# A change to a kernel

A Trainium2 kernel in raw Bass for eight cores. Each change is traced through the code before it is run; then its result is given, and at the end why.

## The kernel

This version passes the check below. Parts that the changes do not touch are left out, as marked.

~~~python
from contextlib import ExitStack
import numpy as np
import concourse.bass as bass
from concourse import mybir
F32 = mybir.dt.float32
F32R = mybir.dt.float32r
BF16 = mybir.dt.bfloat16
I32 = mybir.dt.int32
U32 = mybir.dt.uint32
ALU = mybir.AluOpType
ACT = mybir.ActivationFunctionType
AX = mybir.AxisListType
P = 128
B = 8
S = 256
D = 256
NT = S // P
NF = D // P
H = 16
DH = D // H
G = P // (2 * DH)
NE = 8
FE = 1024
EPS = 1e-5
SCALE = DH ** -0.5
# ... lines 26 to 36 left out
UNITS = ["L0s", "L0c", "L0f1", "L0f2", "L1e", "L1ef", "L1s", "L1c", "L1df", "L2s", "L2c"] + \
# ... lines 38 to 67 left out
for _n, _k in [(n, NF) for n in COLS] + [("L0_xattn_ffn_b1", 8), ("L3_xattn_ffn_b1", 8),
                                         ("experts", NE * FE // P), ("router_w", NF * NE), ("router_b", NE),
                                         ("iota", NE), ("key_ones", 1), ("query_ones", 1), ("even", 1), ("odd", 1), ("heads", 2 * 2 * G), ("ident", P),
                                         ("blocks", LB)]:
    COFF[_n] = _o
# ... lines 73 to 90 stand in the diff
    "L1df": dict(front=12, turned=3),
    "L3f": dict(front=14, turned=4),
    "start": 10,
    "Experts": dict(front=18, turned=4, logits=6),
# ... lines 95 to 99 left out
        self.sem, self.base = sem, base
    def at(self, k):
        return self.sem, self.base + k
class Core:
# ... lines 104 to 123 left out
        self.hi = [sb(f"w_hi{i}", [P, UNIT], F32R) for i in range(HI_SLOTS)]
        self.rows = [sb(f"rows{i}", [P, MAXROWS, D]) for i in range(ROW_SLOTS)]
        self.cols = sb("cols", [P, NCOLS])
        self.sel = sb("sel", [P, 4, G, P], F32R)
# ... lines 128 to 132 left out
        self.exps, self.big = two_kinds("exps_sb", [P, 4 * UNIT])
        tile = lambda i: self.big[:, i * UNIT:(i + 1) * UNIT]
        self.qx = tile(0).rearrange("p (f g s) -> p f g s", f=NF, g=G)
        self.kx = [x.rearrange("p (f g s) -> p f g s", f=NF, g=G) for x in (tile(1), sb("kx_odd", [P, UNIT], F32R)[:, :])]
# ... lines 137 to 142 left out
        self.qh = sb("qh", [P, NF, S], F32R)
        self.ql = sb("ql", [P, NF, S], F32R)
        self.kh = sb("kh", [P, NF, S], F32R)
        self.kl = sb("kl", [P, NF, S], F32R)
        self.xh, self.xl = self.qh, self.ql
        self.vx = sb("vx", [P, NT, NF * G, 2, 2 * DH])
# ... lines 149 to 159 left out
        self.key_bias = sb("key_bias", [P, NT])
        self.key_row = sb("key_row", [1, S + P], F32R)
# ... lines 162 to 169 left out
        self.psum = ctx.enter_context(nc.psum_tensor("psum", [P, 8, 512], F32))
# ... lines 171 to 179 left out
    def keep_warm(self, pe, n, bank):
        for _ in range(n):
            pe.matmul(self.psum[:, bank, :], self.ident_bf[:, :], self.still,
                      start=True, stop=True)
# ... lines 184 to 188 left out
    def bank(self, i, a=2):
        return self.psum[:, i, :].rearrange("p (a n) -> p a n", a=a)
# ... lines 191 to 195 left out
    def unit(self, name):
        return self.ring[UINDEX[name] % RING]
    def unit_ready(self, name):
        i = UINDEX[name]
        return self.unit_in[i % RING].sem, 16 * (i // RING + 1)
# ... lines 201 to 205 left out
class Turn:
    BANKS = 0, 2
    def __init__(self, c, src, ready, out, ln=None, by_tile=True, takes=1):
        self.c, self.src, self.ready, self.out, self.ln = c, src, ready, out, ln
        self.behind = [NT - 1 - t if by_tile else 0 for t in range(NT)]
        self.turned = c.mark("turned", NF)
        self.taken_a = c.mark("turn_taken_act", takes)
        self.taken_v = c.mark("turn_taken_dve", takes)
    def tensor(self, pe):
        c = self.c
        ready, last = self.ready
        pe.wait_ge(*self.taken_a.at(0))
        pe.wait_ge(*self.taken_v.at(0))
        for t in range(NT):
            pe.wait_ge(ready, last - self.behind[t])
            for f in range(NF):
                m = pe.transpose(c.psum[:, self.BANKS[f], t * P:(t + 1) * P], self.src[:, t, f * P:(f + 1) * P], c.ident)
                if t == NT - 1:
                    m.then_inc(self.turned.sem, 1)
# ... lines 225 to 240 left out
    def done(self, eng):
        eng.wait_ge(*self.taken_a.at(1))
        eng.wait_ge(*self.taken_v.at(1))
class SplitTurn(Turn):
    def __init__(self, c, src, ready, ln=None):
        super().__init__(c, src, ready, c.xT, ln, takes=1 if ln else 0)
        self.hi_a, self.hi_v = c.mark("turn_hi_act", 1 if ln else NF), c.mark("turn_hi_dve", 1 if ln else 0)
        self.lo = c.mark("turn_lo", NF)
    def scalar(self, a):
# ... lines 250 to 256 left out
        for f in range(NF):
            a.wait_ge(*self.turned.at(f + 1))
            a.activation(c.xh[:, f, :], c.half(self.BANKS[f]), ACT.Copy).then_inc(self.hi_a.sem, 1)
    def vector(self, v):
        c = self.c
        if self.ln:
            v.wait_ge(*self.turned.at(NF))
# ... lines 264 to 266 left out
        for f in range(NF):
# ... lines 268 to 271 left out
            v.tensor_tensor(c.xl[:, f, :], self.out[:, f, :] if self.ln else c.half(self.BANKS[f]),
                            c.xh[:, f, :].bitcast(F32), ALU.subtract).then_inc(self.lo.sem, 1)
# ... lines 274 to 276 left out
    def done(self, pe):
        pe.wait_ge(*self.lo.at(NF))
class Rstd:
# ... lines 280 to 285 left out
    def stats_of(self, v, t, src):
        v.bn_stats(self.c.stats[:, t, :], src).then_inc(self.stats.sem, 1)
# ... lines 288 to 291 left out
    def scalar(self, a):
        c = self.c
        a.wait_ge(*self.mv.at(NT))
        a.activation(c.lnv[:, :], c.mv[:, :, 1], ACT.Ln, bias=c.eps[:, 0:1]).then_inc(self.lnv.sem, 1)
        a.wait_ge(*self.lnv.at(1))
        a.activation(c.rstd[:, :], c.lnv[:, :], ACT.Exp, scale=-0.5).then_inc(self.rstd.sem, 1)
class Norm:
    def __init__(self, c, src, ready):
        self.c, self.src, self.from_ = c, src, ready
# ... lines 301 to 319 left out
class Finish:
    def __init__(self, c, kind, layer, state, state_ready, bias, g):
        self.c, self.kind, self.layer, self.state, self.from_, self.bias, self.g = c, kind, layer, state, state_ready, bias, g
# ... lines 323 to 339 left out
    def vector(self, v):
# ... lines 341 to 348 left out
        src = out
        if self.kind == "post":
            src = [c.y[:, t, :] for t in range(NT)]
        for t in range(NT):
            v.wait_ge(*self.out_psum.at(t + 1))
            if self.kind == "post":
                v.tensor_tensor(src[t], out[t], c.xb[:, t, :], ALU.add).then_inc(self.yd.sem, 1)
# ... lines 356 to 364 left out
        for t in range(NT):
            last = c.row(self.layer, self.g + 1) if self.kind == "post" else c.xb[:, t, :]
# ... lines 367 to 376 left out
def project_tokens(c, pe, out, w, off, xT):
    for t in range(NT):
        for k in range(NF):
            a = off + k * D
            m = pe.matmul(out[:, t, :], xT[:, k, t * P:(t + 1) * P], w[:, a:a + D], start=k == 0, stop=k == NF - 1)
# ... lines 382 to 388 stand in the diff
    HALVES = 2
    UNITS = HALVES * NT
# ... lines 391 to 396 stand in the diff
        self.kvT, self.kv_ready = kvT if self.cross else c.xT, kv_ready
        n = self.BLOCKS
        mk = c.mark
        self.q_psum, self.k_psum, self.v_psum = mk("q_psum", NF), mk("k_psum", NF), mk("v_psum", 1)
        self.q_hi, self.q_lo, self.k_hi, self.k_lo = mk("q_hi", NF), mk("q_lo", NF), mk("k_hi", NF), mk("k_lo", NF)
# ... lines 402 to 408 stand in the diff
        self.neg_hi, self.neg_lo = mk("neg_hi", n), mk("neg_lo", n)
        self.neg_rows, self.guards = mk("neg_rows", n), mk("guards", n)
        self.keyed, self.exps = mk("keyed_scores", self.UNITS * n), mk("exps", self.UNITS * n)
        self.pv, self.weighted, self.sums_psum = mk("pv", n), mk("weighted", 1), mk("sums_psum", NF)
# ... lines 413 to 420 left out
        self.fill = None
        self.start = None
        self.next = None
        self.ahead = []
        self.zeros = None
        self.masks = {"self": (c.mask_q, c.mask_k), "causal": (c.causal_q, c.causal_k)}.get(mask)
    def queries_of(self, k):
        return slice(k * P if self.mask == "causal" else 0, S)
    def step(self, engine):
        if self.fill:
            next(self.fill[engine])
    def k_proj(self, pe, f):
        project_features(self.c, pe, self.c.half(self.K_BANK[f]), self.c.unit(self.name), NF * D, D, f, self.kvT
                         ).then_inc(self.k_psum.sem, 1)
# ... lines 435 to 474 stand in the diff
        if mask is not None:
            part = mask[:, tile, :] if self.mask == "self" else mask[:, :]
            at = slice(0, S) if self.mask == "self" else slice(tile * P, (tile + 1) * P)
# ... lines 478 to 487 stand in the diff
        elif n == 0:
            pe.wait_ge(*self.q_lo.at(NF))
            if self.cross:
# ... lines 491 to 501 stand in the diff
        seen = slice(0, (t + 1) * P if self.mask == "causal" else S)
        self.scores_of(pe, out, lambda x: c.qx[:, f, 2 * j + x, t * P:(t + 1) * P], lambda x: c.kx[i][:, f, 2 * j + x, :], mask, t, seen
                       ).then_inc(self.scores.sem, 1)
    def guard_rows(self, pe, b):
        c = self.c
        r = self.guard_row(b)
        pe.wait_ge(*self.guards.at(b))
        pe.wait_ge(*self.neg_lo.at(b + 1))
        for g in range(G):
            for t in range(NT):
                m = pe.transpose(self.guard_psum(b)[:, g, t * P:(t + 1) * P], c.negb[b % 2][:, t, g, :], c.ident_bf[:, :],
                                 tile_position=(0, r))
        m.then_inc(self.neg_rows.sem, 1)
    def guard_row(self, b):
        return HALF * self.block(b)[1] + GUARD
# ... lines 517 to 544 stand in the diff
        for g in range(G):
            q = self.queries_of(k)
            m = pe.matmul(self.pv_psum(b, 2 * DH * g)[:, q], c.vx[:, k, f * G + g, i, :],
                          c.e[b % 2][:, k, g, q], start=k == 0, stop=k == NT - 1, tile_position=(0, 2 * DH * g),
                          skip_group_check=True)
        if k == NT - 1:
            m.then_inc(self.pv.sem, 1)
    def pv_psum(self, b, row=None):
        rows = slice(0, P) if row is None else slice(row, row + 2 * DH)
# ... lines 554 to 557 left out
    def sums(self, pe, f, i):
        c = self.c
        if f == 0 and i == 0:
            pe.wait_ge(*self.weighted_even.at(1))
            pe.wait_ge(*self.picked.at(1))
        elif f == 0:
            pe.wait_ge(*self.weighted_odd.at(1))
        elif i == 0:
            pe.wait_ge(*self.picked.at(2))
        else:
            pe.wait_ge(*self.weighted.at(1))
        a = COFF["heads"] + i * 2 * G
        for t in range(NT):
            m = pe.matmul(self.sums_at(f)[:, t, i::2], c.pv_sb[:, f, i, t * P:(t + 1) * P], c.cols[:, a + i:a + 2 * G:2],
                          start=True, stop=True)
        if i:
            m.then_inc(self.sums_psum.sem, 1)
    def product(self, pe, f):
# ... lines 576 to 578 left out
        for t in range(NT):
            a = 3 * NF * D + f * D
            m = pe.matmul(c.half(2 * t), c.on[:, f, t * P:(t + 1) * P], w[:, a:a + D], start=f == 0, stop=f == NF - 1,
                          skip_group_check=True)
# ... lines 583 to 586 left out
    def spread_reciprocals(self, pe, f):
        c = self.c
        pe.wait_ge(*self.rcp_spread.at(f + 1))
        for t in range(NT):
            m = pe.matmul(c.psum[:, self.PV_BANK + f, S + t * P:S + (t + 1) * P],
                          c.rcp[:, f, t * P:(t + 1) * P], c.ident, start=True, stop=True)
        m.then_inc(self.rcp_psum.sem, 1)
    def context_keys(self, pe, f):
# ... lines 595 to 611 stand in the diff
            self.q_proj(pe, f)
            if not self.cross:
                self.k_proj(pe, f)
        if self.start:
# ... lines 616 to 710 stand in the diff
        a.wait_ge(*self.k_psum.at(f + 1))
        a.activation(c.kh[:, f, :], c.half(self.K_BANK[f]), ACT.Identity, bias=c.col(self.bk, f)).then_inc(self.k_hi.sem, 1)
    def q_split(self, a, f):
        c = self.c
        a.wait_ge(*self.q_psum.at(f + 1))
        a.activation(c.qh[:, f, :], c.half(self.Q_BANK[f]), ACT.Identity, bias=c.col(self.bq, f)).then_inc(self.q_hi.sem, 1)
    def k_stacked(self, a, f, i):
        c = self.c
        n = self.mine(f, self.cross)
        a.wait_ge(*self.k_sel.at(2 * f + n // 2))
        h = self.half(i)
        a.activation(c.kx[i][h, f, 0:n, :], self.stack_psum(self.SEL_K[f][0], n)[h], ACT.Identity, bias=c.col("key_ones")[h]
                     ).then_inc(self.kx_a.sem, 1)
    def k_second(self, a):
        c = self.c
        h = self.half(1)
        a.wait_ge(*self.k_sel.at(2))
        a.activation(c.kx[1][h, 0, :, :], self.stack_psum(self.SEL_K[0][0], G)[h], ACT.Identity, bias=c.col("key_ones")[h]
                     ).then_inc(self.kx_a.sem, 1)
    def half(self, i):
        return slice(HALF * i, HALF * (i + 1))
    def q_stacked(self, a, f):
        c = self.c
        n = self.mine(f, False)
        a.wait_ge(*self.q_sel.at(2 * f + n // 2))
        if self.mask == "keys":
            i = a.activation(c.qx[:, f, 0:n, :], self.stack_psum(self.SEL_Q[f][0], n), ACT.Identity, bias=c.col("query_ones"))
        else:
            i = a.activation(c.qx[:, f, 0:n, :], self.stack_psum(self.SEL_Q[f][0], n), ACT.Copy)
        i.then_inc(self.qx_a.sem, 1)
# ... lines 741 to 744 left out
    def scalar(self, a):
# ... lines 746 to 751 left out
        if self.cross:
            self.k_stacked(a, 0, 0)
        for f in range(NF):
            self.q_split(a, f)
            if not self.cross:
                self.k_split(a, f)
# ... lines 758 to 769 stand in the diff
            self.step("scalar")
# ... lines 771 to 787 stand in the diff
        self.fin.scalar(a)
    def take_guards(self, a, b):
        r = self.guard_row(b)
        a.wait_ge(*self.neg_rows.at(b + 1))
        a.activation(self.c.qx[r:r + 3, self.block(b)[0], :, :], self.guard_psum(b), ACT.Copy).then_inc(self.guards.sem, 1)
    def take_weighted(self, a):
        c = self.c
        a.wait_ge(*self.pv.at(self.BLOCKS))
        a.activation(c.pv_sb[:, 1, 1, :], self.pv_psum(self.BLOCKS - 1), ACT.Copy).then_inc(self.weighted.sem, 1)
    def k_rest(self, v, f):
        c = self.c
        v.wait_ge(*self.k_hi.at(f + 1))
        v.scalar_tensor_tensor(c.kl[:, f, :], c.half(self.K_BANK[f]), c.col(self.bk, f), c.kh[:, f, :].bitcast(F32),
                               ALU.add, ALU.subtract).then_inc(self.k_lo.sem, 1)
    def q_rest(self, v, f):
        c = self.c
# ... lines 804 to 819 stand in the diff
        v.wait_ge(*self.k_sel.at(2))
        v.tensor_scalar(c.kx[1][h, 0, :, :], self.stack_psum(self.SEL_K[0][0], G)[h], c.col("key_ones")[h], None, ALU.add
                        ).then_inc(self.kx_v.sem, 1)
    def stacked(self, v):
        c = self.c
        if not self.cross:
            h = self.half(0)
            v.wait_ge(*self.k_sel.at(2))
            v.tensor_scalar(c.kx[0][h, 0, 2:4, :], c.bank(self.SEL_K[0][1])[h], c.col("key_ones")[h], None, ALU.add
                            ).then_inc(self.kx_v.sem, 1)
        v.wait_ge(*self.q_sel.at(2))
# ... lines 831 to 834 left out
        i.then_inc(self.qx_v.sem, 1)
# ... lines 836 to 842 left out
    def take_odd(self, v):
        c = self.c
        v.wait_ge(*self.pv.at(self.BLOCKS - 1))
        v.tensor_copy(c.pv_sb[:, 0, 1, :], self.pv_psum(self.BLOCKS - 2)).then_inc(self.weighted_odd.sem, 1)
    def pick_odd(self, v, f):
        c = self.c
        if f:
            v.wait_ge(*self.weighted.at(1))
        else:
            v.wait_ge(*self.picked.at(1))
        src = c.pv_sb[:, f, 1, :] if f else self.pv_psum(self.BLOCKS - 2)
        v.scalar_tensor_tensor(c.picked[:, f, :], src, c.col("odd"), c.picked[:, f, :], ALU.mult, ALU.add
                               ).then_inc(self.picked.sem, 1)
    def reciprocals(self, v, f):
# ... lines 857 to 860 left out
        v.tensor_copy(c.rcp[:, f, :].rearrange("p (t h d) -> p t h d", t=NT, d=DH),
                      c.rcp_sums[:, f, :, :].unsqueeze(3).broadcast_to([P, NT, 2 * G, DH])).then_inc(self.rcp_spread.sem, 1)
# ... lines 863 to 867 left out
    def normalise(self, v):
        self.take_even(v)
        self.pick_even(v)
        self.take_odd(v)
# ... lines 872 to 896 stand in the diff
        for b in range(self.BLOCKS):
            neg, negb = c.neg[b % 2], c.negb[b % 2]
            for t in range(NT):
                for j in range(self.HALVES):
                    n = self.UNITS * b + self.HALVES * t + j
                    v.wait_ge(*self.scores.at(n + 1))
# ... lines 903 to 911 stand in the diff
            v.wait_ge(*self.neg_hi.at(b + 1))
            v.tensor_tensor(negb[:, :, :, 1], neg[:, :, :], negb[:, :, :, 0], ALU.subtract).then_inc(self.neg_lo.sem, 1)
            self.step("vector")
# ... lines 915 to 922 stand in the diff
        if self.start:
            self.start.double_context(pool)
        pool.wait_ge(*self.maxed.at(1))
        self.fin.gpsimd(pool)
        self.step("gpsimd")
        for layer, *which in self.ahead:
# ... lines 929 to 935 left out
class FeedForward:
    BANKS = (1, 3, 4, 5, 6, 7)
    def __init__(self, c, name, units, hi_slots, hidden, state, state_ready, b1, kind, bias, g, ln=None, full=None):
        self.full = c.hid if full is None else full
        self.hid_hi, self.hid_lo = c.tile(0), c.tile(3)
        self.banks = len(self.BANKS)
        self.place_left = None
        self.fill = None
        self.beside = None
        self.after = None
# ... lines 946 to 951 left out
        self.hi, self.lo = c.mark("hidden_hi", self.n), c.mark("hidden_lo", self.n)
# ... lines 953 to 960 left out
    def split_ahead(self, pool, m):
        c = self.c
        w = c.unit(self.units[m])
        hi, lo = self.weights(m)
        pool.wait_ge(*c.unit_ready(self.units[m]))
        if self.place_left:
            pool.wait_ge(*self.place_left[m])
        for x in range(PIECES):
            if x:
                pool.wait_ge(*self.w_lo.at(PIECES * m + x))
            pool.tensor_copy(hi[:, piece(x)], w[:, piece(x)]).then_inc(self.w_hi.sem, 1)
# ... lines 972 to 976 left out
    def tensor(self, pe):
# ... lines 978 to 986 left out
        for j in range(n):
            if j >= self.banks:
                pe.wait_ge(*self.taken(j - self.banks))
            out = c.half(self.BANKS[j % self.banks])
            columns = [slice(k * self.hidden + j * P, k * self.hidden + (j + 1) * P) for k in range(NF)]
# ... lines 992 to 1005 left out
        for j in range(n):
            if self.after and j == n - 1:
                self.after.turn_context(pe)
            pe.wait_ge(*self.lo.at(j + 1))
# ... lines 1010 to 1016 left out
    def scalar(self, a):
# ... lines 1018 to 1023 left out
        for j in range(self.n):
            a.wait_ge(*self.hid_psum.at(j + 1))
            bias = dict(bias=c.col(self.b1, j)) if self.b1 else {}
            src = c.half(self.BANKS[j % self.banks])
            a.activation(self.hid_hi[:, j, :], src, ACT.Relu, **bias).then_inc(self.hi.sem, 1)
            if j % 2 == 0:
                a.activation(self.full[:, j, :], src, ACT.Relu, **bias).then_inc(self.full_a.sem, 1)
# ... lines 1031 to 1035 left out
    def vector(self, v):
# ... lines 1037 to 1040 left out
        for j in range(self.n):
            if j % 2:
                v.wait_ge(*self.hi.at(j + 1))
                src = c.half(self.BANKS[j % self.banks])
# ... lines 1045 to 1061 left out
class LinearAttention:
# ... lines 1063 to 1066 left out
        self.next = None
        self.turn = Turn(c, state, state_ready, c.xT)
        self.cross = context is not None
# ... lines 1070 to 1077 left out
        self.v_psum, self.vo, self.kv_psum, self.bd = mk(kv + "v_psum", 1), mk(kv + "v", 1), mk(kv + "kv_psum", 1), mk(kv + "blocks", 1)
# ... lines 1079 to 1085 left out
        self.qT, self.kt, self.mT, self.vo_sb, self.bd_sb, self.kvT = c.rcp, c.on, c.y, c.vo, c.bd, c.xT
# ... lines 1087 to 1094 left out
    def v_proj(self, pe):
        project_tokens(self.c, pe, self.c.bank(self.V), self.c.unit(self.name), 2 * NF * D, self.kvT).then_inc(self.v_psum.sem, 1)
# ... lines 1097 to 1113 left out
    def tensor(self, pe):
# ... lines 1115 to 1149 left out
        for f in range(NF):
            pe.wait_ge(*(self.mt_a, self.mt_v)[f].at(1))
            for t in range(NT):
                a = 3 * NF * D + f * D
                m = pe.matmul(c.half(2 * t), self.mT[:, f, t * P:(t + 1) * P], w[:, a:a + D], start=f == 0, stop=f == NF - 1,
                              skip_group_check=True)
# ... lines 1156 to 1227 left out
class ContextNorm:
# ... lines 1229 to 1233 left out
        self.turned, self.taken = c.mark("normed_context_turned", 1), c.mark("normed_context_taken", NF)
# ... lines 1235 to 1242 left out
    def take(self, a):
        c = self.c
        a.wait_ge(*self.turned.at(1))
        for f in range(NF):
            a.activation(c.ctxnT[:, f, :], c.bank(self.BANK)[:, f, :], ACT.Identity, bias=c.col("L2_xattn_ca_kv_ln_b", f),
                         scale=c.col("L2_xattn_ca_kv_ln_g", f)).then_inc(self.taken.sem, 1)
# ... lines 1249 to 1257 left out
        self.psum, self.taken = mk("psum", self.STEPS), mk("taken", self.STEPS)
        self.exp, self.keys, self.queries = mk("exp", 2), mk("keys", 2), mk("queries", 2)
# ... lines 1260 to 1262 left out
        self.xb, self.scaled, self.done = mk("plus_bias", 2), mk("scaled", 2 * NT), mk("done", 2 * NT)
        self.ready = self.done.at(2 * NT)
        self.bank = c.bank(self.BANK)
        self.norm = None
        slot = [c.hid[:, 2 * i:2 * i + 2, :] for i in range(4)]
        self.exps, self.relus, self.kt, self.qT = slot
# ... lines 1269 to 1393 left out
        psum = self.bank.rearrange("p a n -> p (a n)")[:, 0:NF * LB].rearrange("p (f n) -> p f n", f=NF)
# ... lines 1395 to 1463 left out
class Experts:
    NB = FE // P // 2
    BANKS = (3, 4, 5, 1)
    LAST_OUT = 0, 2
    OUT = 6
    AHEAD = HI_SLOTS // 2
    def __init__(self, c, state_ready, ln):
# ... lines 1471 to 1475 left out
        self.lg_psum, self.step, self.top = mk("logits_psum", 1), mk("gate_step", 10), mk("gate_top", 2 * NT)
# ... lines 1477 to 1489 left out
        for e in range(NE):
            c.unit_done[f"E{e}1"], c.unit_done[f"E{e}2"] = self.hid_psum.at(self.NB * (e + 1)), self.out.at(e + 1)
            for m in range(2):
                ahead = e < self.AHEAD
                hi, lo = ("pool", "pool") if ahead else ("act", ("dve", "pool")[m])
# ... lines 1495 to 1497 left out
    def unit(self, e, m):
        c = self.c
        i = UINDEX[f"E{e}{m + 1}"] % RING
        return c.ring[i], c.ring_lo[i], c.hi[(2 * e + m) % HI_SLOTS]
# ... lines 1502 to 1505 left out
    def make_hi(self, eng, copy, e, m):
        c = self.c
        who, n, _, _ = self.plan[e, m]
        w, lo, hi = self.unit(e, m)
# ... lines 1510 to 1512 left out
    def make_lo(self, eng, e, m, at=slice(0, UNIT)):
        who_hi, n_hi, who, n = self.plan[e, m]
        w, lo, hi = self.unit(e, m)
# ... lines 1516 to 1518 left out
    def split_ahead(self, pool, e, m):
        who_hi, n_hi, who_lo, n_lo = self.plan[e, m]
        w, lo, hi = self.unit(e, m)
# ... lines 1522 to 1596 left out
    def scalar(self, a):
# ... lines 1598 to 1605 left out
        for e in range(NE):
            for j in range(self.NB):
# ... lines 1608 to 1610 left out
                for f in (2 * j, 2 * j + 1):
                    a.activation(c.hid[:, f, :], c.bank(self.BANKS[j])[:, f % 2, :], ACT.Gelu,
                                 bias=c.col("experts", e * FE // P + f)).then_inc(self.gelu.sem, 1)
# ... lines 1614 to 1661 left out
        def step(ins):
            n[0] += 1
            ins.then_inc(self.step.sem, 1)
            v.wait_ge(*self.step.at(n[0]))
# ... lines 1666 to 1747 left out
                         d["rows"][ROFF[name]:ROFF[name] + n, :].partition_broadcast(P)).then_inc(sem, 16)
# ... lines 1749 to 1762 left out
                a.dma_start(kr, d["key_row"]).then_inc(mask_in.sem, 16)
# ... lines 1764 to 1768 left out
            def tensor(self, pe):
                pe.wait_ge(*set_up.at(1))
                for _ in range(WARM["start"]):
                    pe.matmul(c.psum[:, 7, :], c.mask_q[:, 0, 0:P], c.mask_k[:, :, :].rearrange("p t s -> p (t s)"), start=True, stop=True)
                pe.wait_ge(*cols_in.at(16))
                pe.wait_ge(*set_up.at(3))
# ... lines 1775 to 1825 left out
        l0s = add(Attention(c, "L0s", x_in.at(16), "L0_xattn_sa_bq", "L0_xattn_sa_bk", "post", 2, mask="self", by_tile=False))
# ... lines 1827 to 1829 left out
        l0s.next, l0s.start = l0c, start
# ... lines 1831 to 1835 left out
        fill = dict.fromkeys(("tensor", "scalar", "vector", "gpsimd"))
        l0s.fill_left, l0c.fill_left = context.taken.at(7), context.taken.at(context.STEPS - 1)
        l0s.values_bank = context.taken.at(2)
        l0s.fill = l0c.fill = l0f.fill = fill
# ... lines 1840 to 1844 left out
        l1s.next = l0f.after = l1c
# ... lines 1846 to 1850 left out
        l2s.next = l2c
# ... lines 1852 to 1856 left out
        l3s.next = l3c
# ... lines 1858 to 1861 left out
        l0s.ahead = [(l0f, 0), (l0f, 1)]
        l2s.ahead = [(moe, 0, 0), (moe, 0, 1)]
        l2c.ahead = [(moe, 1, 0), (moe, 1, 1)]
        l3s.ahead = [(l3f, 0), (l3f, 1)]
# ... lines 1866 to 1973 left out
        mask, keys = a["mask_Bx1xSxS2_if1"][b, 0], a["mask_Bx1x1xS2_if1"][b, 0, 0]
# ... lines 1975 to 1986 left out
~~~

## The check

Each version is built for the chip and then run in the instruction-level simulator with its race detector on. The run must end, and the outputs must be finite and agree with the reference within bounds. A version can fail by a data race, a semaphore race, a deadlock, NaN or inf, wrong values, a read of memory that it has not written, or a refusal by the build. The simulator fills memory that was never written with NaN and refuses most reads of bytes that still belong to an earlier tile.

## Change 1, to the kernel above

~~~diff
--- before.py
+++ after.py
@@ -73,18 +73,12 @@
     _o += _k
 NCOLS = _o
 WARM = {
-    "L0s": dict(front=0, turned=14, split=1, evac=2, guards=4, rows2=1, rows3=0, loop_start=0, columns=0, loop=0, weighted=2,
-                sums=3, spread=3, product=3),
-    "L0c": dict(front=8, turned=3, split=2, evac=1, guards=4, rows2=2, rows3=0, loop_start=0, columns=0, loop=0, weighted=2,
-                sums=3, spread=4, product=3),
-    "L2s": dict(front=24, turned=3, split=1, evac=1, guards=2, rows2=1, rows3=1, loop_start=0, columns=0, loop=1, weighted=2,
-                sums=3, spread=3, product=3),
-    "L2c": dict(front=4, turned=3, split=2, evac=1, guards=3, rows2=1, rows3=1, loop_start=0, columns=0, loop=1, weighted=2,
-                sums=3, spread=4, product=3),
-    "L3s": dict(front=14, turned=3, split=1, evac=1, guards=2, rows2=1, rows3=1, loop_start=0, columns=0, loop=1, weighted=2,
-                sums=3, spread=3, product=3),
-    "L3c": dict(front=4, turned=3, split=2, evac=1, guards=3, rows2=1, rows3=1, loop_start=0, columns=0, loop=1, weighted=2,
-                sums=3, spread=4, product=3),
+    "L0s": dict(front=0, turned=14, rows=3, columns=0, weighted=1, spread=2),
+    "L0c": dict(front=6, turned=0, rows=2, columns=2, weighted=2, spread=2),
+    "L2s": dict(front=20, turned=3, rows=3, columns=0, weighted=1, spread=2),
+    "L2c": dict(front=1, turned=0, rows=2, columns=2, weighted=2, spread=2),
+    "L3s": dict(front=12, turned=3, rows=3, columns=0, weighted=1, spread=2),
+    "L3c": dict(front=1, turned=0, rows=2, columns=2, weighted=2, spread=2),
     "L0f": dict(front=14, turned=3),
     "L1s": dict(front=3, turned=2, queries=2, message=6, product=1),
     "L1c": dict(front=11, turned=3, queries=6, message=6, product=1),
@@ -382,7 +376,6 @@
     return m
 class Attention:
     Q_BANK, K_BANK = (3, 0), (4, 5)
-    SEL_K, SEL_Q = ((6, 7), (4, 5)), ((2, 3), (6, 7))
     ROW_BANKS, GUARD_BANK, COLUMN_BANK, PV_BANK = (0, 1, 2), 3, 4, 6
     LAST_BANK = 1
     BLOCKS = 2 * NF
@@ -391,6 +384,8 @@
     def __init__(self, c, name, state_ready, bq, bk, kind, g, mask=None, ln=None, kvT=None, kv_ready=None, by_tile=True):
         self.c, self.name, self.bq, self.bk, self.mask = c, name, bq, bk, mask
         self.cross = kvT is not None
+        self.SEL_K = (6, 7), ((4, 5) if self.cross else (6, 7))
+        self.SEL_Q = (2, 3), ((6, 7) if self.cross else (4, 5))
         self.V_BANK = 1 if self.cross else self.PV_BANK + 1
         self.norm = Norm(c, c.X, state_ready) if ln else None
         self.turn = Turn(c, c.xn if ln else c.X, self.norm.ready if ln else state_ready, c.xT, ln, by_tile)
@@ -402,7 +397,7 @@
         self.q_sel, self.k_sel = mk("q_stacked", NF * G // 2), mk("k_stacked", NF * G // 2)
         self.qx_a, self.qx_v = mk("qx_act", NF), mk("qx_dve", 1)
         self.kx_a, self.kx_v = mk("kx_act", 3 if self.cross else 4), mk("kx_dve", 1)
-        self.kx_at = {(0, 0): (1, 0), (0, 1): (1, 1), (1, 0): (2, 1), (1, 1): (3, 1)} if self.cross else \
+        self.kx_at = {(0, 0): (1, 0), (0, 1): (0, 1), (1, 0): (2, 1), (1, 1): (3, 1)} if self.cross else \
                      {(0, 0): (1, 1), (0, 1): (2, 1), (1, 0): (3, 1), (1, 1): (4, 1)}
         self.vx = mk("values", 2)
         self.scores, self.maxed = mk("scores", self.UNITS * n), mk("maxed", self.UNITS * n)
@@ -435,40 +430,71 @@
     def q_proj(self, pe, f):
         project_features(self.c, pe, self.c.half(self.Q_BANK[f]), self.c.unit(self.name), 0, D, f, self.c.xT
                          ).then_inc(self.q_psum.sem, 1)
-    def v_proj(self, pe):
-        project_tokens(self.c, pe, self.c.bank(self.V_BANK), self.c.unit(self.name), 2 * NF * D, self.kvT
-                       ).then_inc(self.v_psum.sem, 1)
+    def v_proj(self, pe, t):
+        c = self.c
+        w, out = c.unit(self.name), c.bank(self.V_BANK)
+        for k in range(NF):
+            a = 2 * NF * D + k * D
+            m = pe.matmul(out[:, t, :], self.kvT[:, k, t * P:(t + 1) * P], w[:, a:a + D], start=k == 0, stop=k == NF - 1)
+        if t == NT - 1:
+            m.then_inc(self.v_psum.sem, 1)
+    def own_values(self, pe, t):
+        self.keys_there(pe, 1, 1)
+        pe.wait_ge(*self.c.unit_ready(self.name))
+        if self.fill:
+            pe.wait_ge(*self.values_bank)
+        self.v_proj(pe, t)
     def block(self, b):
         return b % NF, b // NF
     def keys_there(self, pe, f, i):
         a, v = self.kx_at[f, i]
         pe.wait_ge(*self.kx_a.at(a))
         pe.wait_ge(*self.kx_v.at(v))
-    def stack(self, pe, banks, which, hi, lo, f, lo_ready, done, early, mask=None):
-        c = self.c
-        out = lambda g: c.psum[:, banks[g // 2], (g % 2) * S:(g % 2 + 1) * S]
-        def high(g):
-            pe.matmul(out(g), c.sel[:, which, g, :], hi[:, f, :], start=g % 2 == 0, stop=False, skip_group_check=True)
-        for g in range(early):
-            high(g)
-        pe.wait_ge(*lo_ready)
-        for bank in range(G // 2):
-            here = range(2 * bank, 2 * bank + 2)
-            for g in here:
-                if g >= early:
-                    high(g)
-            for g in here:
-                m = pe.matmul(out(g), c.sel[:, which + 1, g, :], lo[:, f, :], start=False, stop=mask is None, skip_group_check=True)
-                if mask is not None:
-                    m = pe.matmul(out(g), mask[:, S:S + P], mask[:, 0:S], start=False, stop=True, skip_group_check=True)
-            m.then_inc(done.sem, 1)
+    def stack_psum_of(self, banks, g):
+        return self.c.psum[:, banks[g // 2], (g % 2) * S:(g % 2 + 1) * S]
+    def stack_high(self, pe, banks, which, hi, f, gs):
+        for g in gs:
+            pe.matmul(self.stack_psum_of(banks, g), self.c.sel[:, which, g, :], hi[:, f, :], start=g % 2 == 0, stop=False, skip_group_check=True)
+    def stack_low(self, pe, banks, which, lo, f, gs, done, mask=None):
+        for g in gs:
+            out = self.stack_psum_of(banks, g)
+            m = pe.matmul(out, self.c.sel[:, which + 1, g, :], lo[:, f, :], start=False, stop=mask is None, skip_group_check=True)
+            if mask is not None:
+                m = pe.matmul(out, mask[:, S:S + P], mask[:, 0:S], start=False, stop=True, skip_group_check=True)
+            if g % 2:
+                m.then_inc(done.sem, 1)
     def stack_k(self, pe, f):
-        pe.wait_ge(*self.k_hi.at(NF if f else 1))
-        mask = self.c.key_row[0:1, :] if self.mask == "keys" else None
-        self.stack(pe, self.SEL_K[f], 2, self.c.kh, self.c.kl, f, self.k_lo.at(NF if f else 1), self.k_sel, 0 if f else G, mask)
-    def stack_q(self, pe, f):
-        pe.wait_ge(*self.q_hi.at(f + 1))
-        self.stack(pe, self.SEL_Q[f], 0, self.c.qh, self.c.ql, f, self.q_lo.at(f + 1), self.q_sel, G if f else G // 2)
+        c = self.c
+        mask = c.key_row[0:1, :] if self.mask == "keys" else None
+        pe.wait_ge(*self.k_hi.at(f + 1))
+        if f and self.cross:
+            pe.wait_ge(*self.k_lo.at(NF))
+        elif f:
+            self.keys_there(pe, 0, 0)
+            self.keys_there(pe, 0, 1)
+        self.stack_high(pe, self.SEL_K[f], 2, c.kh, f, range(G))
+        pe.wait_ge(*self.k_lo.at(f + 1))
+        self.stack_low(pe, self.SEL_K[f], 2, c.kl, f, range(G), self.k_sel, mask)
+    def first_queries(self, pe):
+        c = self.c
+        first, rest = range(G // 2), range(G // 2, G)
+        pe.wait_ge(*self.q_hi.at(1))
+        self.stack_high(pe, self.SEL_Q[0], 0, c.qh, 0, first)
+        pe.wait_ge(*self.q_lo.at(1))
+        self.stack_low(pe, self.SEL_Q[0], 0, c.ql, 0, first, self.q_sel)
+        self.stack_high(pe, self.SEL_Q[0], 0, c.qh, 0, rest)
+        self.stack_low(pe, self.SEL_Q[0], 0, c.ql, 0, rest, self.q_sel)
+    def second_queries_high(self, pe):
+        if self.cross:
+            self.keys_there(pe, 0, 0)
+            self.keys_there(pe, 0, 1)
+        else:
+            pe.wait_ge(*self.k_lo.at(NF))
+        pe.wait_ge(*self.q_hi.at(NF))
+        self.stack_high(pe, self.SEL_Q[1], 0, self.c.qh, 1, range(G))
+    def second_queries_low(self, pe):
+        pe.wait_ge(*self.q_lo.at(NF))
+        self.stack_low(pe, self.SEL_Q[1], 0, self.c.ql, 1, range(G), self.q_sel)
     def scores_of(self, pe, out, lhs, rhs, mask, tile, seen):
         for x in range(2):
             m = pe.matmul(out[:, x, seen], lhs(x), rhs(x)[:, seen], start=x == 0, stop=mask is None, skip_group_check=True)
@@ -478,10 +504,12 @@
             m = pe.matmul(out[:, :, at], self.c.ident_bf[:, :], part.unsqueeze(1).broadcast_to([P, 2, at.stop - at.start]),
                           start=False, stop=True, skip_group_check=True)
         return m
-    def score_rows(self, pe, b, t, j):
-        c = self.c
+    def place_of(self, n):
+        return (n // self.UNITS, *divmod(n % self.UNITS, self.HALVES))
+    def score_rows(self, pe, n):
+        c = self.c
+        b, t, j = self.place_of(n)
         f, i = self.block(b)
-        n = self.UNITS * b + self.HALVES * t + j
         rows = len(self.ROW_BANKS)
         if n >= rows:
             pe.wait_ge(*self.maxed.at(n - rows + 1))
@@ -491,11 +519,15 @@
                 pe.wait_ge(*self.vx.at(2))
             if self.zeros:
                 pe.wait_ge(*self.zeros)
-        if t == 0 and j == 0:
+        if n == 0:
+            pe.wait_ge(*self.qx_a.at(1))
+            pe.wait_ge(*self.kx_a.at(1))
+        elif n == 1:
+            pe.wait_ge(*self.qx_v.at(1))
+            self.keys_there(pe, 0, 0)
+        elif t == 0 and j == 0:
             if i == 0:
                 pe.wait_ge(*self.qx_a.at(f + 1))
-                if f == 0:
-                    pe.wait_ge(*self.qx_v.at(1))
             self.keys_there(pe, f, i)
         out = c.bank(self.ROW_BANKS[n % rows])
         mask = self.masks[0] if self.masks else None
@@ -517,28 +549,31 @@
     def guard_psum(self, b):
         r = self.guard_row(b)
         return self.c.psum[r:r + 3, self.GUARD_BANK, :].bitcast(BF16).rearrange("p (g s) -> p g s", s=S)
-    def score_columns(self, pe, b, k):
-        c = self.c
+    def score_columns(self, pe, x):
+        c = self.c
+        b, k, j = self.place_of(x)
         f, i = self.block(b)
         mask = self.masks[1] if self.masks else None
-        if k == 0:
+        if k == 0 and j == 0:
             pe.wait_ge(*self.guards.at(b + 1))
-        for j in range(self.HALVES):
-            x = self.UNITS * b + self.HALVES * k + j
-            if x < self.HALVES:
+        if x < self.HALVES:
+            if self.cross:
                 self.keys_there(pe, 1, 1)
             else:
-                pe.wait_ge(*self.exps.at(x - 1))
-            c.keep_warm(pe, WARM[self.name]["columns"], self.COLUMN_BANK + j)
-            self.scores_of(pe, c.bank(self.COLUMN_BANK + j), lambda x: c.kx[i][:, f, 2 * j + x, k * P:(k + 1) * P],
-                           lambda x: c.qx[:, f, 2 * j + x, :], mask, k, self.queries_of(k)).then_inc(self.keyed.sem, 1)
+                pe.wait_ge(*self.qx_a.at(NF))
+        else:
+            pe.wait_ge(*self.exps.at(x - 1))
+        self.scores_of(pe, c.bank(self.COLUMN_BANK + j), lambda x: c.kx[i][:, f, 2 * j + x, k * P:(k + 1) * P],
+                       lambda x: c.qx[:, f, 2 * j + x, :], mask, k, self.queries_of(k)).then_inc(self.keyed.sem, 1)
     def values(self, pe, b, k):
         c = self.c
         f, i = self.block(b)
         if b == 0 and k == 0:
-            pe.wait_ge(*self.qx_a.at(NF))
-        if b == 0 and not self.cross:
-            pe.wait_ge(*self.vx.at(2))
+            if self.cross:
+                pe.wait_ge(*self.qx_a.at(NF))
+            else:
+                self.keys_there(pe, 1, 1)
+                pe.wait_ge(*self.vx.at(2))
         if self.fill and b == self.BLOCKS // 2 and k == 0:
             pe.wait_ge(*self.fill_left)
         pe.wait_ge(*self.exps.at(self.UNITS * b + 2 * (k + 1)))
@@ -595,17 +630,19 @@
         pe.wait_ge(*self.c.unit_ready(self.name))
         pe.wait_ge(*self.kv_ready)
         self.k_proj(pe, f)
-    def tensor(self, pe):
-        c = self.c
+    def front(self, pe):
+        c = self.c
+        warm = WARM[self.name]
         if self.cross:
             self.context_keys(pe, 1)
-            self.v_proj(pe)
+            for t in range(NT):
+                self.v_proj(pe, t)
             self.stack_k(pe, 0)
-        c.keep_warm(pe, WARM[self.name]["front"], self.GUARD_BANK)
+        c.keep_warm(pe, warm["front"], self.GUARD_BANK)
         self.turn.tensor(pe)
         if self.cross:
             self.stack_k(pe, 1)
-        c.keep_warm(pe, WARM[self.name]["turned"], self.GUARD_BANK)
+        c.keep_warm(pe, warm["turned"], self.GUARD_BANK)
         pe.wait_ge(*(self.start.first_ready if self.start else c.unit_ready(self.name)))
         self.turn.done(pe)
         for f in range(NF):
@@ -616,95 +653,143 @@
             self.start.turn_context(pe)
             for mark in self.start.selected:
                 pe.wait_ge(*mark)
-        c.keep_warm(pe, WARM[self.name]["split"], 2)
         if not self.cross:
             self.stack_k(pe, 0)
-        self.stack_q(pe, 0)
-        if self.cross:
-            self.keys_there(pe, 0, 1)
-            self.stack_q(pe, 1)
-            pe.wait_ge(*self.vx.at(2))
-        else:
-            self.stack_k(pe, 1)
-        pe.wait_ge(*self.q_lo.at(NF))
-        c.keep_warm(pe, WARM[self.name]["evac"], 0)
+        self.first_queries(pe)
+        self.second_queries_high(pe)
         if self.start:
             for mark in self.start.ready:
                 pe.wait_ge(*mark)
-        for n in range(len(self.ROW_BANKS)):
-            self.score_rows(pe, 0, *divmod(n, self.HALVES))
+        self.score_rows(pe, 0)
+        self.second_queries_low(pe)
+        self.score_rows(pe, 1)
+        self.score_rows(pe, 2)
         if not self.cross:
-            self.keys_there(pe, 0, 1)
-            self.stack_q(pe, 1)
-        self.score_rows(pe, 0, 1, 1)
-        self.score_rows(pe, 1, 0, 0)
+            self.stack_k(pe, 1)
+        self.score_rows(pe, 3)
+        c.keep_warm(pe, warm["rows"], self.GUARD_BANK)
+        self.score_rows(pe, 4)
+        self.score_rows(pe, 5)
+    def middle_self(self, pe):
+        self.guard_rows(pe, 0)
+        self.score_rows(pe, 6)
+        self.score_rows(pe, 7)
+        if self.fill:
+            self.keys_there(pe, 1, 1)
+            self.step("tensor")
+            self.step("tensor")
+        else:
+            self.own_values(pe, 0)
+        self.score_rows(pe, 8)
+        self.score_columns(pe, 0)
+        self.score_rows(pe, 9)
+        self.score_columns(pe, 1)
+        if self.fill:
+            self.own_values(pe, 0)
+        self.own_values(pe, 1)
+        self.score_columns(pe, 2)
+        self.score_rows(pe, 10)
+        self.guard_rows(pe, 1)
+        self.score_rows(pe, 11)
+        self.score_columns(pe, 3)
+        if self.fill:
+            pe.wait_ge(*self.vx.at(2))
+            self.step("tensor")
+        self.score_rows(pe, 12)
+        self.score_rows(pe, 13)
+        self.score_columns(pe, 4)
+        self.score_columns(pe, 5)
+        self.guard_rows(pe, 2)
+        self.score_rows(pe, 14)
+        self.step("tensor")
+        self.score_columns(pe, 6)
+        self.score_rows(pe, 15)
+        self.score_columns(pe, 7)
+        self.values(pe, 0, 0)
+        self.values(pe, 0, 1)
+        self.values(pe, 1, 0)
+        self.step("tensor")
+        self.score_columns(pe, 8)
+        self.score_columns(pe, 9)
+        self.guard_rows(pe, 3)
+        self.step("tensor")
+        self.values(pe, 1, 1)
+        self.score_columns(pe, 10)
+        self.values(pe, 2, 0)
+        self.score_columns(pe, 11)
+        self.step("tensor")
+    def middle_cross(self, pe):
+        self.score_rows(pe, 6)
+        self.guard_rows(pe, 0)
+        self.score_rows(pe, 7)
         self.keys_there(pe, 1, 1)
-        c.keep_warm(pe, WARM[self.name]["guards"], 5)
-        self.guard_rows(pe, 0)
-        self.score_rows(pe, 1, 0, 1)
-        c.keep_warm(pe, WARM[self.name]["rows2"], 5)
-        self.score_rows(pe, 1, 1, 0)
-        pe.wait_ge(*self.qx_a.at(NF))
         if self.fill:
+            pe.wait_ge(*self.qx_a.at(NF))
             self.step("tensor")
-        c.keep_warm(pe, WARM[self.name]["rows3"], 5)
-        self.score_rows(pe, 1, 1, 1)
-        if self.fill:
             self.step("tensor")
-        c.keep_warm(pe, WARM[self.name]["loop_start"], 5)
-        for b in range(self.BLOCKS - 1):
-            ahead = b + 2 < self.BLOCKS
-            self.score_columns(pe, b, 0)
-            if ahead:
-                self.score_rows(pe, b + 2, 0, 0)
-            if b == 0 and not self.cross:
-                pe.wait_ge(*c.unit_ready(self.name))
-                if self.fill:
-                    pe.wait_ge(*self.values_bank)
-                self.v_proj(pe)
-            else:
-                if self.fill:
-                    self.step("tensor")
-                else:
-                    if b == 1 and not self.cross:
-                        pe.wait_ge(*self.vx.at(2))
-                    c.keep_warm(pe, WARM[self.name]["loop"], 7)
-            if b:
-                self.values(pe, b - 1, 0)
-            self.guard_rows(pe, b + 1)
-            self.score_columns(pe, b, 1)
-            if ahead:
-                self.score_rows(pe, b + 2, 0, 1)
-                self.score_rows(pe, b + 2, 1, 0)
-            if b:
-                self.values(pe, b - 1, 1)
-            if ahead:
-                self.score_rows(pe, b + 2, 1, 1)
-            if self.fill:
-                if b == 0 and not self.cross:
-                    pe.wait_ge(*self.vx.at(2))
-                self.step("tensor")
-        last = self.BLOCKS - 1
-        self.score_columns(pe, last, 0)
-        self.values(pe, last - 1, 0)
-        self.values(pe, last - 1, 1)
-        self.score_columns(pe, last, 1)
+        else:
+            self.c.keep_warm(pe, WARM[self.name]["columns"], 5)
+        self.score_columns(pe, 0)
+        self.score_rows(pe, 8)
+        self.score_rows(pe, 9)
+        self.score_columns(pe, 1)
+        self.step("tensor")
+        self.score_rows(pe, 10)
+        self.score_columns(pe, 2)
+        self.guard_rows(pe, 1)
+        self.score_columns(pe, 3)
+        self.score_rows(pe, 11)
+        self.step("tensor")
+        self.values(pe, 0, 0)
+        self.score_rows(pe, 12)
+        self.score_rows(pe, 13)
+        self.score_columns(pe, 4)
+        self.score_rows(pe, 14)
+        self.score_columns(pe, 5)
+        self.guard_rows(pe, 2)
+        self.score_rows(pe, 15)
+        self.step("tensor")
+        self.score_columns(pe, 6)
+        self.values(pe, 0, 1)
+        self.score_columns(pe, 7)
+        self.values(pe, 1, 0)
+        self.step("tensor")
+        self.score_columns(pe, 8)
+        self.score_columns(pe, 9)
+        self.guard_rows(pe, 3)
+        self.step("tensor")
+        self.score_columns(pe, 10)
+        self.values(pe, 1, 1)
+        self.values(pe, 2, 0)
+        self.score_columns(pe, 11)
+        self.step("tensor")
+    def tensor(self, pe):
+        c = self.c
+        warm = WARM[self.name]
+        self.front(pe)
+        if self.cross:
+            self.middle_cross(pe)
+        else:
+            self.middle_self(pe)
+        self.score_columns(pe, 12)
+        self.score_columns(pe, 13)
+        self.values(pe, 2, 1)
+        self.score_columns(pe, 14)
         self.sums(pe, 0, 0)
+        self.score_columns(pe, 15)
         self.sums(pe, 0, 1)
-        self.values(pe, last, 0)
-        c.keep_warm(pe, WARM[self.name]["weighted"], self.GUARD_BANK)
+        self.values(pe, 3, 0)
+        self.values(pe, 3, 1)
+        self.spread_reciprocals(pe, 0)
         self.sums(pe, 1, 0)
-        self.spread_reciprocals(pe, 0)
-        self.values(pe, last, 1)
+        c.keep_warm(pe, warm["weighted"], 5)
+        self.sums(pe, 1, 1)
         self.product(pe, 0)
-        c.keep_warm(pe, WARM[self.name]["sums"], 5)
-        self.sums(pe, 1, 1)
+        self.spread_reciprocals(pe, 1)
         if self.next:
             self.next.context_keys(pe, 0)
         else:
-            c.keep_warm(pe, WARM[self.name]["spread"], 5)
-        self.spread_reciprocals(pe, 1)
-        c.keep_warm(pe, WARM[self.name]["product"], 1)
+            c.keep_warm(pe, warm["spread"], 5)
         self.product(pe, 1)
     def k_split(self, a, f):
         c = self.c
@@ -758,12 +843,15 @@
         if not self.cross:
             self.k_stacked(a, 0, 0)
         self.q_stacked(a, 0)
-        if not self.cross:
-            self.k_second(a)
         if self.start:
             self.start.take_context(a)
-        self.k_stacked(a, 1, 0)
-        self.q_stacked(a, 1)
+        if self.cross:
+            self.k_stacked(a, 1, 0)
+            self.q_stacked(a, 1)
+        else:
+            self.k_second(a)
+            self.q_stacked(a, 1)
+            self.k_stacked(a, 1, 0)
         self.k_stacked(a, 1, 1)
         self.take_guards(a, 0)
         for _ in range(2):
@@ -771,17 +859,19 @@
         for b in range(self.BLOCKS):
             if b >= 2:
                 a.wait_ge(*self.pv.at(b - 1))
-            for k in range(NT):
-                for j in range(self.HALVES):
-                    a.wait_ge(*self.keyed.at(self.UNITS * b + self.HALVES * k + j + 1))
-                    bias = dict(bias=c.key_bias[:, k:k + 1]) if self.mask == "keys" else {}
-                    q = self.queries_of(k)
-                    a.activation(c.e[b % 2][:, k, 2 * j:2 * j + 2, q], c.bank(self.COLUMN_BANK + j)[:, :, q], ACT.Exp, scale=SCALE, **bias
-                                 ).then_inc(self.exps.sem, 1)
-                if k == 0 and b + 1 < self.BLOCKS:
-                    self.take_guards(a, b + 1)
-                if b + 1 < self.BLOCKS and (b or k or self.cross):
-                    self.step("scalar")
+            for n in range(self.UNITS):
+                k, j = divmod(n, self.HALVES)
+                x = self.UNITS * b + n
+                a.wait_ge(*self.keyed.at(x + 1))
+                bias = dict(bias=c.key_bias[:, k:k + 1]) if self.mask == "keys" else {}
+                q = self.queries_of(k)
+                a.activation(c.e[b % 2][:, k, 2 * j:2 * j + 2, q], c.bank(self.COLUMN_BANK + j)[:, :, q], ACT.Exp, scale=SCALE, **bias
+                             ).then_inc(self.exps.sem, 1)
+                if b + 1 < self.BLOCKS:
+                    if n == (1 if b else 2):
+                        self.take_guards(a, b + 1)
+                    if j and (b or k or self.cross):
+                        self.step("scalar")
         self.take_weighted(a)
         if self.next:
             self.next.k_split(a, 0)
@@ -804,16 +894,15 @@
         v.wait_ge(*self.q_hi.at(f + 1))
         v.scalar_tensor_tensor(c.ql[:, f, :], c.half(self.Q_BANK[f]), c.col(self.bq, f), c.qh[:, f, :].bitcast(F32),
                                ALU.add, ALU.subtract).then_inc(self.q_lo.sem, 1)
-    def spread_values(self, v):
+    def spread_values(self, v, x):
         c = self.c
         v.wait_ge(*c.rows_ready(self.name))
         v.wait_ge(*self.v_psum.at(1))
         src = c.bank(self.V_BANK).rearrange("p t (u x d) -> p t u x d", x=2, d=DH)
         bv = c.row(self.name, 0).rearrange("p (u x d) -> p u x d", x=2, d=DH)
-        for x in range(2):
-            v.tensor_tensor(c.vx[:, :, :, x, x * DH:(x + 1) * DH], src[:, :, :, x, :],
-                            bv[:, :, x, :].unsqueeze(1).broadcast_to([P, NT, H // 2, DH]), ALU.add
-                            ).then_inc(self.vx.sem, 1)
+        v.tensor_tensor(c.vx[:, :, :, x, x * DH:(x + 1) * DH], src[:, :, :, x, :],
+                        bv[:, :, x, :].unsqueeze(1).broadcast_to([P, NT, H // 2, DH]), ALU.add
+                        ).then_inc(self.vx.sem, 1)
     def keys_second(self, v):
         c = self.c
         h = self.half(1)
@@ -872,25 +961,29 @@
         self.pick_odd(v, 0)
         self.reciprocals(v, 0)
         self.multiply(v, 0)
+        self.pick_odd(v, 1)
         self.reciprocals(v, 1)
-        self.pick_odd(v, 1)
         self.multiply(v, 1)
     def vector(self, v):
         c = self.c
         if self.norm:
             self.norm.find(v)
         if self.cross:
-            self.k_rest(v, 1)
+            self.k_rest(v, 0)
         if self.norm:
             self.norm.apply(v)
+        if self.cross:
+            self.k_rest(v, 1)
         self.turn.vector(v)
         if self.cross:
-            self.spread_values(v)
+            self.spread_values(v, 0)
             self.keys_second(v)
         for f in range(NF):
             self.q_rest(v, f)
             if not self.cross:
                 self.k_rest(v, f)
+            elif f == 0:
+                self.spread_values(v, 1)
         if self.start:
             self.start.set_masks(v)
         self.stacked(v)
@@ -903,9 +996,9 @@
                     keys = (t + 1) * P if self.mask == "causal" else S
                     v.tensor_reduce(neg[:, t, 2 * j:2 * j + 2], c.bank(self.ROW_BANKS[n % len(self.ROW_BANKS)])[:, :, 0:keys],
                                     AX.X, ALU.max, negate=True).then_inc(self.maxed.sem, 1)
-                if b == 2 and t == 0 and not self.cross:
-                    self.spread_values(v)
-                elif b >= 2 and t == 0:
+                    if b == 2 and n % self.UNITS in (1, 2) and not self.cross:
+                        self.spread_values(v, n % self.UNITS - 1)
+                if t == 0 and (b == 2 and self.cross or b == 3):
                     self.step("vector")
             v.wait_ge(*self.maxed.at(self.UNITS * (b + 1)))
             v.tensor_reduce(negb[:, :, :, 0], neg[:, :, :].unsqueeze(3), AX.X, ALU.max).then_inc(self.neg_hi.sem, 1)
@@ -915,8 +1008,6 @@
         for _ in range(2):
             self.step("vector")
         self.normalise(v)
-        if self.next:
-            self.next.k_rest(v, 0)
         self.fin.vector(v)
     def gpsimd(self, pool):
         c = self.c
~~~

### Trace

1. The hunks, in diff order.
 - `WARM`: new keys and counts for the six attentions.
 - Class constants: `SEL_K`/`SEL_Q` become per-instance. Self: K (6,7),(6,7), Q (2,3),(4,5). Cross: K (6,7),(4,5), Q (2,3),(6,7).
 - `kx_at[0,1]` for cross goes from (1,1) to (0,1).
 - `v_proj` is split by t. `own_values` is new. `stack` is split into high and low parts.
 - `score_rows` and `score_columns` take a flat unit number, with changed waits. `values` has changed waits.
 - `tensor` becomes `front`, `middle_self`/`middle_cross` and a new tail.
 - Scalar: `k_second`, `q_stacked(1)`, `k_stacked(1,0)` are reordered. `take_guards(b+1)` comes after n==2 for b=0 and n==1 later.
 - Vector: `spread_values` is split by x, `k_rest(0)` moves from the previous attention to this one, and `pick_odd(1)` goes before `reciprocals(1)`.

2. `WARM`. Printed readers use `front`, `turned`, `rows`, `columns`, `weighted`, `spread`. `columns` is read only in `middle_cross` without fill. Every key read exists, so this closes.

3. Stacking banks, self. Does `second_queries_high` overwrite live K projections in banks 4 and 5? `pe.wait_ge(*self.k_lo.at(NF))` follows both `k_rest` reads, and each of those waits for `k_hi`. Closed. `stack_k(1)` reuses 6 and 7. Their readers are `k_stacked(0,0)` (kx_a 1), `k_second` (kx_a 2) and `stacked` (kx_v 1), and `keys_there(0,0)` and `(0,1)` wait for all three. `first_queries` writes bank 3 (Q_BANK[0]) only after `q_lo.at(1)`. Closed.

4. Stacking banks, cross. `stack_k(1)` writes 4 and 5 after `k_lo.at(NF)`. `second_queries_high` writes 6 and 7 after kx_a 1 and kx_v 1. With (0,1) now (0,1), `keys_second` on VectorE is the printed writer of kx[1] half 1, f=0, and it gives kx_v 1. Closed.

5. `k_rest(0)` now reads bank 4 later. On PE, `context_keys(1)` writes 5, `v_proj` 1, `stack_k(0)` 6 and 7, the turn 0 and 2, and the warm matmuls 3. `stack_k(0)` waits for `k_lo.at(1)`, and VectorE supplies it before `norm.apply`, so the turn can start. Some Finish and Norm lines are left out, but no printed line makes a cycle.

6. First row units. n=0 has b=0, t=0, j=0 and reads groups 0 and 1. `q_lo.at(NF)` frees bank 0, and qx_a 1 and kx_a 1 cover the ScalarE writes. n=1 reads groups 2 and 3 and waits for qx_v 1 and `keys_there(0,0)`. Bank 3 of the stacked queries is read before qx_v 1, so `rows` warm matmuls there are safe. The body of `mine` is left out; the `2:4` slice in `stacked` fits this split. n=2 writes bank 2, already drained by qx_a 1.

7. First column units. Self: banks 4 and 5 hold stacked queries for f=1, and `qx_a.at(NF)` is waited for. Cross: they hold stacked keys, and `keys_there(1,1)` is waited for. `own_values` writes bank 7 after `keys_there(1,1)`, and self `values` waits for `vx.at(2)`. Closed.

8. Guards. `take_guards(a, b)` writes `qx[r:r+3, self.block(b)[0], :, :]`, where r is `HALF * i + GUARD`. block(0) is (0,0), block(1) is (1,0), block(2) is (0,1) and block(3) is (1,1). So blocks 0 and 2 share the f=0 half of qx. A row score reads `c.qx[:, f, 2 * j + x, t * P:(t + 1) * P]`, which is all 128 partitions. Unit 8 (b=2, f=0, t=0, j=0) therefore reads the three partitions that `take_guards(0)` writes, for groups 0 and 1.

9. What orders unit 8 with `take_guards(0)` in `middle_self`? Without fill the PE order is `guard_rows(0)`, rows 6 and 7, `own_values(0)`, row 8, `score_columns(0)`.
 - `guard_rows(0)` gives neg_rows 1. ScalarE waits for it and only then writes qx and gives guards 1.
 - Row 6 waits for maxed 4 and row 7 for maxed 5.
 - `own_values(0)` waits for kx_a 4, kx_v 1 and the weights. `k_stacked(1,1)`, which gives kx_a 4, stands before `take_guards(0)` on ScalarE.
 - Row 8 waits for maxed 6, and `keys_there(0,1)` gives kx_a 2 and kx_v 1.
 - The first PE wait for guards 1 is in `score_columns(0)`, after row 8.

10. Can VectorE carry the order? maxed 6 follows the reduction of unit 5, which waits for scores 6 only. The printed parts of the vector loop up to there have no wait on ScalarE's guards. The opposite order is not given either: ScalarE needs only neg_rows 1, which PE signals before row 8 is issued. The removed sequence had `score_columns(b, 0)` with its guard wait before `score_rows(b + 2, 0, 0)`, so the removed block took that order with it. The architecture page of the Trainium skill says that engines run in parallel and synchronise only through semaphores, so this read and this write are unordered.

11. Is the overlap harmless? kx[1] is written by printed lines only in half 1 and presumably holds zeros in half 0, so the product may be unchanged. The bytes still overlap while ScalarE writes them, and a race detector goes by accesses. With fill (L0s) a `step("tensor")` might bring an order; the step bodies are left out. L2s and L3s are not in the printed `l0s.fill = l0c.fill = l0f.fill` assignment and take `own_values(0)`.

12. The same pattern at units 12 and 13 (b=3, f=1) against `take_guards(1)`. ScalarE writes f=1 after exps 3. PE in `middle_self` passes `score_columns(3)` with exps 2, then issues row 12 with maxed 10. guards 2 is waited for in `score_columns(4)`, later. In `middle_cross`, `values(0, 0)` waits for exps 2 and row 12 again precedes `score_columns(4)`. For cross, row 8 is after `score_columns(0)` and is clean, but row 12 is not.

13. Deadlock at the middle. ScalarE waits for neg_rows 2 after exps 3. PE issues `score_columns(2)`, then `guard_rows(1)`, whose guards 1 was given earlier, before `score_columns(3)`. neg_rows 3 is waited for after exps 6; columns 4 and 5 precede `guard_rows(2)`. VectorE waits for v_psum after unit 9, and PE issues `own_values(1)` before row 10. No cycle.

14. Tail. `sums(0,1)` needs weighted_odd, given by pv 3 from `values(2,1)`. `spread_reciprocals(0)` needs sums_psum 1. `sums(1,1)` gives sums_psum 2 before `spread_reciprocals(1)`, and VectorE does `pick_odd(1)` on `weighted` before `reciprocals(1)`. These advance.

15. Ranking: row 8 against `take_guards(0)` in L2s and L3s has no ordering path in the printed lines, and row 12 against `take_guards(1)` repeats it in self and cross. Values probably stay right, and no hang was found. The forecast is a data race on the guard partitions of qx between a TensorE read and a ScalarE write. The remaining doubt is an order hidden in omitted lines.

Verdict before the run: it fails with a data race (chance of passing: 12 in 100).

### Result

The version failed with a data race.

~~~text
RaceCondition: Single-core race (core 0)
READ(exps_sb_r) without proper synchronization with prior op WRITE(exps_sb_r) which is Activation instruction #26, but this READ is only synchronized with Activation instructions through #24.
Prior Instruction I-3636 : ACT Activation wait:S[neg_rows]>=2 out=[dt.float32r@exps_sb_r_set+263168:[[8192, 3], [1, 1024]]] in=[dt.bfloat16@psum_set+265216:[[8192, 3], [1, 1024]], 0, 1, 0] func=ActivationFunctionType.Copy  update:S[guards]++1
Current Instruction I-374 :  PE Matmult wait:S[kx_dve]>=1 out=[dt.float32@psum_set:[[4096, 128], [1, 256]]] in=[dt.float32r@kx_odd_set+1024:[[2048, 128], [1, 256]], dt.float32r@exps_sb_r_set+1024:[[8192, 128], [1, 128]]] start_tensor_calc=True stop_tensor_calc=False tile_size=(128, 128) tile_position=(0, 0) 
~~~

## Trying a fix

Step 12: `neg_rows>=2` is `take_guards(1)`, Activation #26; the `exps_sb_r` read at +1024 against `kx_odd` is row unit 12, synchronized only through #24. Row units 8 and 12 need `guards` 1 and 2 first, so the wait belongs in `score_rows`, which also mends step 9.

~~~diff
--- before.py
+++ after.py
@@ -529,4 +529,6 @@
             if i == 0:
                 pe.wait_ge(*self.qx_a.at(f + 1))
+            else:
+                pe.wait_ge(*self.guards.at(b - 1))
             self.keys_there(pe, f, i)
         out = c.bank(self.ROW_BANKS[n % rows])
~~~

Blocks 2 and 3 now wait for guards 1 and 2 before their first row read, and program order covers their other rows. Guards 1 needs `guard_rows(0)`; guards 2 needs columns 2 and `guard_rows(1)`, all issued earlier on TensorE, so no printed cycle appears. A hidden second fault is possible: in L0s only six tensor steps precede `values(2, 0)`, which waits for `context.taken.at(7)`, and the step bodies are left out. Chance of passing: 66 in 100.

The patched version deadlocked.

~~~text
DeadlockException: Deadlock detected!
simulate(): machine quiescent with 15 timeline(s) still parked — deadlock:
  Core 0: PE waits for ACT, ACT waits for PE.
  Core 0: PE is stuck at I-480 (EventSemaphore, just before kernel.py:584): context_taken (Sem172) is 6 and must be >= 7. ACT I-3717 (Activation, kernel.py:1438) would add 1, but comes 20 instructions after I-3678, where ACT is stuck; 6 more instructions
~~~

### A second try, on top of the first

The first race no longer shows; a deadlock that it hid now does. PE stands at I-480 with `context_taken` 6, needing 7, which fits `pe.wait_ge(*self.fill_left)` in `values(2, 0)` of L0s. The change issues that call after six tensor steps; the removed loop had issued seven, and columns 12 and 13. ACT is stuck before I-3717, and the message is cut; likely it lacks column unit 11 or the seventh step, both of which stand behind the wait. The repair must let PE issue that work first. Placing `values(2, 0)` after columns 12 and 13, directly before `values(2, 1)`, restores the old order. `middle_cross` has the same slip: seven steps instead of eight before the call, so it moves too.

~~~diff
--- before.py
+++ after.py
@@ -718,5 +718,4 @@
         self.values(pe, 1, 1)
         self.score_columns(pe, 10)
-        self.values(pe, 2, 0)
         self.score_columns(pe, 11)
         self.step("tensor")
@@ -763,5 +762,4 @@
         self.score_columns(pe, 10)
         self.values(pe, 1, 1)
-        self.values(pe, 2, 0)
         self.score_columns(pe, 11)
         self.step("tensor")
@@ -776,4 +774,5 @@
         self.score_columns(pe, 12)
         self.score_columns(pe, 13)
+        self.values(pe, 2, 0)
         self.values(pe, 2, 1)
         self.score_columns(pe, 14)
~~~

Both paths now issue every tensor step and columns 11 to 13 before the `fill_left` wait, as the earlier loop did. Exps 13 needs only pv 2, given by `values(1, 1)`, and columns 12 and 13 need guards 4 and exps 12, neither of which depends on block 2 values. The step count is restored. Risks are another dependency inside the left-out steps, or a later race in L0c or the tail. Chance of passing: 77 in 100.

The patched version passed the check.

The run confirms that the race and the deadlock are gone; row 8's wait and the `middle_cross` move were not tested alone, and nothing was run on a chip. The patch cures both faults but gives up the early place of `values(2, 0)`, without fill too. What ACT lacked was guessed from left-out lines. "Exps 13 needs only pv 2" is false: it also waits for `keyed` 13, from columns 12, now ahead of the call.

## Why change 1 failed

For the race, the rule from the skill's architecture page is that engines are ordered only by semaphores. Before the change, the guard wait in `score_columns(b, 0)` stood ahead of `score_rows(b + 2, 0, 0)` and covered the shared `qx` half. A wait for guards b - 1 at the first row unit of blocks 2 and 3 supplies that order again.

The second fault needs its own rule: an engine issues its instructions in order, so a wait must not stand ahead of work that its own signal needs. `fill_left` is a count on `context_taken`; the message names a ScalarE instruction that would raise it, and says that ScalarE in turn waits for TensorE. Which TensorE work ScalarE lacks is inferred, since the message is cut and the step bodies are left out. In the removed order the seventh L0s step, and in cross the eighth, came before `values(2, 0)`, as did columns 12 and 13.

Whether a chip gets wrong numbers from the race is unclear: the three rows may meet zeros in `kx[1]`, whose initialisation is left out.

The trace in hindsight. The forecast was right. Step 8 found the shared partitions and step 12 named the exact pair. Step 15 ranked row 8 in L2s and L3s first, while the run reported row 12 first, likely in L0s; whether row 8 races was not run alone.

Step 13 found no cycle and step 15 no hang, but neither counted the fill steps against `fill_left`. The first repair then ran into that deadlock, at count 6 of 7. The patched version issues the seventh step before the call and passes. Steps 5, 6 and 11 leaned on left-out lines or a presumption.

To carry over. When row scores of a later block are moved ahead of an earlier block's column scores, check that a wait for the earlier block's guards still precedes the later block's first read of the shared `qx` half, since that read takes all partitions. Also recount fill steps before any moved call that waits on `fill_left`.
